# A change to a kernel

A Trainium2 kernel in raw Bass. Each change is traced through the code before it is run; then its result is given, and at the end why.

## The inputs

From the reference program:

~~~python
kernel_name = 'mk_dlrm_tower_d1_rec_r8_4f7285'
~~~

The reference program's inputs, by name, type and shape:

~~~text
r_dense_features: float32 [2048, 128]
ids: int32 [2048, 26]
tbl_0: float32 [1250, 128]
tbl_1: float32 [125000, 128]
tbl_2: float32 [1250, 128]
tbl_3: float32 [1000, 128]
tbl_4: float32 [1250, 128]
tbl_5: float32 [1000, 128]
tbl_6: float32 [1250, 128]
tbl_7: float32 [1250, 128]
tbl_8: float32 [1250, 128]
tbl_9: float32 [1250, 128]
tbl_10: float32 [1000, 128]
tbl_11: float32 [1250, 128]
tbl_12: float32 [1000, 128]
tbl_13: float32 [12500, 128]
tbl_14: float32 [1250, 128]
tbl_15: float32 [1000, 128]
tbl_16: float32 [1000, 128]
tbl_17: float32 [1250, 128]
tbl_18: float32 [1000, 128]
tbl_19: float32 [12500, 128]
tbl_20: float32 [12500, 128]
tbl_21: float32 [1250, 128]
tbl_22: float32 [1250, 128]
tbl_23: float32 [12500, 128]
tbl_24: float32 [12500, 128]
tbl_25: float32 [12500, 128]
W_top1: float32 [607, 512]
b_top1: float32 [512]
W_top2: float32 [512, 256]
b_top2: float32 [256]
W_top3: float32 [256, 1]
~~~

## The kernel

This version passes the check below.

~~~python
import concourse.bass as bass
from concourse import mybir
from contextlib import ExitStack
P = 128
QUAD = 32
def dlrm_tower_kernel(nc, dense, ids, tables, W1, b1, W2, b2, W3, y):
    fp32 = mybir.dt.float32
    ALU = mybir.AluOpType
    ACT = mybir.ActivationFunctionType
    B, D = dense.shape
    F = len(tables)
    N = F + 1
    H1, H2 = W2.shape
    TILES = B // P
    PAIR_ROWS = N * (N - 1) // 2
    GROUP = 4
    GROUPS = -(-N // GROUP)
    LANES = P // QUAD
    MQ = -(-(N - 1) // LANES)
    UNITS = 4
    UG = P // LANES // UNITS
    BANK = 512
    GB = BANK // P
    HC1, HC2 = H1 // P, H2 // P
    def columns(q):
        return min(MQ, N - 1 - MQ * q)
    def rows_of_chunk(mm):
        return QUAD * sum(mm < columns(q) for q in range(LANES))
    def pair_row(n, m):
        return D + n * (2 * N - n - 1) // 2 + (m - n - 1)
    def group_size(k):
        return min(GROUP, N - GROUP * k)
    pair_runs = []
    for n in range(N - 1):
        for q in range(LANES):
            lo = max(0, n - MQ * q)
            if lo < columns(q):
                pair_runs.append((n, lo, columns(q), q))
    ctx = ExitStack()
    with ctx:
        def sb(name, shape, dt=fp32):
            return ctx.enter_context(nc.sbuf_tensor(name, shape, dt))
        def pb(name, shape):
            return ctx.enter_context(nc.psum_tensor(name, shape, fp32))
        def sem(name):
            return ctx.enter_context(nc.semaphore(name))
        idx = sb("idx", [P, 2, F], mybir.dt.int32)
        ident = sb("ident", [P, P])
        w_dense = sb("w_dense", [D, H1])
        w_dense2 = sb("w_dense2", [D, H1])
        w_pair = sb("w_pair", [P, MQ, H1])
        w2_sb = sb("w2_sb", [P, HC1, H2])
        w3_sb = sb("w3_sb", [P, HC2])
        b1_sb = sb("b1_sb", [P, HC1])
        b2_sb = sb("b2_sb", [P, HC2])
        emb = sb("emb", [P, 2, N, D])
        featT = sb("featT", [D, 2, P, QUAD])
        denseT = sb("denseT", [D, 2, P])
        pairs = sb("pairs", [P, 2, MQ, P])
        h1 = sb("h1", [P, 2, HC1, P])
        h2 = sb("h2", [P, 2, HC2, P])
        y_sb = sb("y_sb", [P, TILES])
        ps_t = pb("ps_t", [P, 2, GROUP, P])
        ps_g = pb("ps_g", [P, 2, UG, P])
        ps_m = pb("ps_m", [P, 2, BANK])
        s_wd, s_wp, s_w2 = (sem(n) for n in ("s_wd", "s_wp", "s_w2"))
        s_gather = [[sem(f"s_gather{b}_{k}") for k in range(GROUPS)] for b in range(2)]
        s_idx = [sem(f"s_idx{b}") for b in range(2)]
        s_dense = [sem(f"s_dense{b}") for b in range(2)]
        s_open = sem("s_open")
        s_out = sem("s_out")
        s_ident0, s_ident, s_zero, s_zero_feat, s_wsum = (
            sem(n) for n in ("s_ident0", "s_ident", "s_zero", "s_zero_feat", "s_wsum"))
        s_tr, s_gram, s_p1, s_p2, s_py = (sem(n) for n in ("s_tr", "s_gram", "s_p1", "s_p2", "s_py"))
        s_tr_v, s_tr_a, s_dt = sem("s_tr_v"), sem("s_tr_a"), sem("s_dt")
        s_gram_v, s_gram_a = sem("s_gram_v"), sem("s_gram_a")
        s_h1_v, s_h1_a, s_h2_v, s_h2_a, s_y = (
            sem(n) for n in ("s_h1_v", "s_h1_a", "s_h2_v", "s_h2_a", "s_y"))
        block = ctx.enter_context(nc.Block())
        dense_t = dense.rearrange("(p t) d -> t p d", t=TILES)
        ids_t = ids.rearrange("(p t) f -> t p f", t=TILES)
        def unit_move(b, u, j, q):
            c = columns(q)
            m0 = (N - 1) * j + MQ * q
            s0 = u * UG * LANES + j
            return (pairs[QUAD * q:QUAD * (q + 1), b, 0:c, s0:s0 + LANES * (UG - 1) + 1:LANES]
                    .rearrange("p m g -> p g m"),
                    ps_g[QUAD * j:QUAD * (j + 1), u % 2, :, m0:m0 + c])
        def both_tiles(eng, tile):
            for b in range(2):
                tile(0, b, True)
            with eng.Fori(1, TILES // 2) as i:
                for b in range(2):
                    tile(i, b, False)
        @block.sync
        def _(sp):
            def load_tile(i, b):
                sp.dma_start(idx[:, b, :], ids_t[2 * i + b]).then_inc(s_idx[b], 16)
                sp.dma_start(emb[:, b, 0, :], dense_t[2 * i + b]).then_inc(s_dense[b], 16)
            for b in range(2):
                load_tile(0, b)
            sp.dma_start(w_dense[:], W1[0:D, :]).then_inc(s_wd, 16)
            sp.dma_start(w_dense2[:], W1[D + PAIR_ROWS:D + PAIR_ROWS + D, :]).then_inc(s_wd, 16)
            sp.dma_start(w2_sb[:], W2.rearrange("(c p) n -> p c n", p=P)).then_inc(s_w2, 16)
            with nc.allow_non_contiguous_dma(reason="bias and last-layer vectors, 4 bytes a partition"):
                sp.dma_start(b1_sb[:], b1.rearrange("(c p) -> p c", p=P)).then_inc(s_w2, 16)
                sp.dma_start(b2_sb[:], b2.rearrange("(c p) -> p c", p=P)).then_inc(s_w2, 16)
                sp.dma_start(w3_sb[:], W3.rearrange("(c p) o -> p (c o)", p=P)).then_inc(s_w2, 16)
            sp.wait_ge(s_zero, 1)
            for n, lo, hi, q in pair_runs:
                r = pair_row(n, 1 + MQ * q + lo)
                part = QUAD * q + n
                sp.dma_start(w_pair[part:part + 1, lo:hi, :],
                             W1[r:r + hi - lo, :].rearrange("(a r) h -> a r h", a=1)).then_inc(s_wp, 16)
            with sp.Fori(1, TILES // 2) as i:
                for b in range(2):
                    sp.wait_ge(s_tr, (2 * i + b - 1) * GROUPS)
                    load_tile(i, b)
            sp.wait_ge(s_y, TILES)
            sp.dma_start(y.rearrange("(p t) o -> p (t o)", t=TILES), y_sb[:]).then_inc(s_out, 16)
            sp.wait_ge(s_out, 16)
        @block.gpsimd
        def _(pool):
            def tile(i, b, first):
                t = 2 * i + b
                pool.wait_ge(s_idx[b], 16 * (i + 1))
                pool.sem_inc(s_open, 1)
                for k in range(GROUPS):
                    for n in range(max(1, GROUP * k), GROUP * k + group_size(k)):
                        pool.indirect_dma_start(
                            emb[:, b, n, :], None, tables[n - 1][:, :],
                            bass.IndirectOffsetOnAxis(ap=idx[:, b, n - 1:n], axis=0),
                        ).then_inc(s_gather[b][k], 16)
            pool.wait_ge(s_ident0, 1)
            pool.affine_select(out=ident[:], in_=ident[:], compare_op=ALU.not_equal, fill=1.0, base=0,
                               pattern=[[-1, P]], channel_multiplier=1).then_inc(s_ident, 1)
            both_tiles(pool, tile)
        @block.vector
        def _(dve):
            nc.vector.memset(w_pair[:], 0.0).then_inc(s_zero, 1)
            nc.vector.memset(featT[:, :, :, N:QUAD], 0.0).then_inc(s_zero_feat, 1)
            nc.vector.memset(ident[:], 0.0).then_inc(s_ident0, 1)
            dve.wait_ge(s_wd, 32)
            nc.vector.tensor_tensor(w_dense[:], w_dense[:], w_dense2[:], ALU.add).then_inc(s_wsum, 1)
            dve.wait_ge(s_w2, 64)
            def tile(i, b, first):
                t = 2 * i + b
                for k in range(GROUPS):
                    if (GROUPS * b + k) % 2 == 0:
                        if not first:
                            dve.wait_ge(s_p1, HC1 * (t - 1))
                        dve.wait_ge(s_tr, t * GROUPS + k + 1)
                        if k == 0:
                            nc.vector.tensor_copy(denseT[:, b, :], ps_t[:, GROUPS * b % 2, 0, :]).then_inc(s_dt, 1)
                        g = group_size(k)
                        nc.vector.tensor_copy(
                            featT[:, b, :, GROUP * k:GROUP * k + g].rearrange("p s f -> p f s"),
                            ps_t[:, (GROUPS * b + k) % 2, 0:g, :]).then_inc(s_tr_v, 1)
                for u in range(UNITS):
                    dve.wait_ge(s_gram, t * UNITS + u + 1)
                    for j in (0, 1):
                        for q in range(LANES):
                            nc.vector.tensor_copy(*unit_move(b, u, j, q)).then_inc(s_gram_v, 1)
                for c in range(1, HC1, 2):
                    dve.wait_ge(s_p1, HC1 * t + c + 1)
                    if not first:
                        dve.wait_ge(s_p2, HC2 * (t - 1))
                    nc.vector.tensor_scalar(h1[:, b, c, :], ps_m[:, 1, 0:P], b1_sb[:, c:c + 1], 0.0,
                                            ALU.add, ALU.max).then_inc(s_h1_v, 1)
                dve.wait_ge(s_p2, HC2 * t + 2)
                nc.vector.tensor_scalar(h2[:, b, 1, :], ps_m[:, 1, 0:P], b2_sb[:, 1:2], 0.0,
                                        ALU.add, ALU.max).then_inc(s_h2_v, 1)
            both_tiles(dve, tile)
        @block.scalar
        def _(act):
            act.wait_ge(s_w2, 64)
            def tile(i, b, first):
                t = 2 * i + b
                for k in range(GROUPS):
                    if (GROUPS * b + k) % 2 == 1:
                        if not first:
                            act.wait_ge(s_p1, HC1 * (t - 1))
                        act.wait_ge(s_tr, t * GROUPS + k + 1)
                        if k == 0:
                            nc.scalar.copy(denseT[:, b, :], ps_t[:, GROUPS * b % 2, 0, :]).then_inc(s_dt, 1)
                        g = group_size(k)
                        nc.scalar.copy(
                            featT[:, b, :, GROUP * k:GROUP * k + g].rearrange("p s f -> p f s"),
                            ps_t[:, (GROUPS * b + k) % 2, 0:g, :]).then_inc(s_tr_a, 1)
                for u in range(UNITS):
                    act.wait_ge(s_gram, t * UNITS + u + 1)
                    for j in (2, 3):
                        for q in range(LANES):
                            nc.scalar.copy(*unit_move(b, u, j, q)).then_inc(s_gram_a, 1)
                for c in range(0, HC1, 2):
                    act.wait_ge(s_p1, HC1 * t + c + 1)
                    if not first:
                        act.wait_ge(s_p2, HC2 * (t - 1))
                    nc.scalar.activation(h1[:, b, c, :], ps_m[:, 0, 0:P], ACT.Relu,
                                         bias=b1_sb[:, c:c + 1]).then_inc(s_h1_a, 1)
                act.wait_ge(s_p2, HC2 * t + 1)
                nc.scalar.activation(h2[:, b, 0, :], ps_m[:, 0, 0:P], ACT.Relu,
                                     bias=b2_sb[:, 0:1]).then_inc(s_h2_a, 1)
                act.wait_ge(s_py, t + 1)
                nc.scalar.copy(y_sb[:, bass.ds(t, 1)], ps_m[:, 0, 0:1]).then_inc(s_y, 1)
            both_tiles(act, tile)
        @block.tensor
        def _(pe):
            pe.wait_ge(s_ident, 1)
            def transposes(i, b, first):
                t = 2 * i + b
                for k in range(GROUPS):
                    kk = GROUPS * b + k
                    if kk >= 2 or not first:
                        pe.wait_ge(s_tr_v if kk % 2 == 0 else s_tr_a, i * GROUPS + kk // 2)
                    if k == 2:
                        pe.wait_ge(s_dt, t + 1)
                    landed = group_size(k) - (k == 0)
                    if k == 0:
                        pe.wait_ge(s_dense[b], 16 * (i + 1))
                    pe.wait_ge(s_gather[b][k], 16 * landed * (i + 1))
                    for x in range(group_size(k)):
                        last = nc.tensor.transpose(ps_t[:, kk % 2, x, :], emb[:, b, GROUP * k + x, :], ident[:])
                    last.then_inc(s_tr, 1)
            def tile(i, b, first):
                t = 2 * i + b
                transposes(i, b, first)
                pe.wait_ge(s_tr_v, i * GROUPS + (GROUPS * b + GROUPS + 1) // 2)
                pe.wait_ge(s_tr_a, i * GROUPS + (GROUPS * b + GROUPS) // 2)
                for u in range(UNITS):
                    if u >= 2 or not (first and b == 0):
                        pe.wait_ge(s_gram_v, (t * UNITS + u - 1) * 2 * LANES)
                        pe.wait_ge(s_gram_a, (t * UNITS + u - 1) * 2 * LANES)
                    for g in range(UG):
                        s0 = (u * UG + g) * LANES
                        last = nc.tensor.matmul(ps_g[:, u % 2, g, 0:LANES * (N - 1)],
                                                featT[:, b, s0:s0 + LANES, :],
                                                featT[:, b, s0:s0 + LANES, 1:N], start=True, stop=True)
                    last.then_inc(s_gram, 1)
                if first and b == 0:
                    pe.wait_ge(s_wsum, 1)
                    pe.wait_ge(s_wp, 16 * len(pair_runs))
                    pe.wait_ge(s_w2, 64)
                pe.wait_ge(s_dt, t + 1)
                pe.wait_ge(s_gram_v, (t + 1) * UNITS * 2 * LANES)
                pe.wait_ge(s_gram_a, (t + 1) * UNITS * 2 * LANES)
                for c in range(HC1):
                    if c >= 2:
                        pe.wait_ge(s_h1_v if c % 2 else s_h1_a, HC1 // 2 * t + c // 2)
                    elif not (first and b == 0):
                        pe.wait_ge(s_h2_v if c % 2 else s_y, t)
                    cols = slice(c * P, (c + 1) * P)
                    nc.tensor.matmul(ps_m[:, c % 2, 0:P], w_dense[:, cols], denseT[:, b, :], start=True, stop=False)
                    for mm in range(MQ):
                        rows = rows_of_chunk(mm)
                        last = nc.tensor.matmul(ps_m[:, c % 2, 0:P], w_pair[0:rows, mm, cols], pairs[0:rows, b, mm, :],
                                                start=False, stop=(mm == MQ - 1))
                    last.then_inc(s_p1, 1)
                pe.wait_ge(s_h1_a, HC1 // 2 * (t + 1))
                pe.wait_ge(s_h1_v, HC1 // 2 * (t + 1))
                for c2 in range(HC2):
                    for c in range(HC1):
                        last = nc.tensor.matmul(ps_m[:, c2, 0:P], w2_sb[:, c, c2 * P:(c2 + 1) * P], h1[:, b, c, :],
                                                start=(c == 0), stop=(c == HC1 - 1))
                    last.then_inc(s_p2, 1)
                pe.wait_ge(s_h2_a, t + 1)
                pe.wait_ge(s_h2_v, t + 1)
                for c2 in range(HC2):
                    last = nc.tensor.matmul(ps_m[:, 0, 0:1], h2[:, b, c2, :], w3_sb[:, c2:c2 + 1],
                                            start=(c2 == 0), stop=(c2 == HC2 - 1))
                last.then_inc(s_py, 1)
            both_tiles(pe, tile)
_F = 26
_INS = (['r_dense_features', 'ids'] + [f'tbl_{f}' for f in range(_F)]
        + ['W_top1', 'b_top1', 'W_top2', 'b_top2', 'W_top3'])
def kernel(**inputs):
    import numpy as _np
    import concourse.bacc as _bacc
    from concourse import mybir as _mybir
    from concourse.bass_utils import run_bass_kernel_spmd as _run
    nc = _bacc.Bacc("TRN2", target_bir_lowering=False, num_devices=1)
    arrays, args = {}, []
    for name in _INS:
        a = _np.ascontiguousarray(inputs[name])
        arrays[f"in_{name}_dram"] = a
        args.append(nc.dram_tensor(f"in_{name}_dram", a.shape, _mybir.dt.from_np(a.dtype), kind="ExternalInput").ap())
    batch = inputs['r_dense_features'].shape[0]
    out = nc.dram_tensor("out_0_dram", (batch, 1), _mybir.dt.float32, kind="ExternalOutput").ap()
    dlrm_tower_kernel(nc, args[0], args[1], args[2:2 + _F], *args[2 + _F:], out)
    r = _run(nc, [arrays], core_ids=[0])
    return r.results[0]["out_0_dram"]
~~~

## The check

Each version is built for the chip and then run in the instruction-level simulator with its race detector on. The run must end, and the outputs must be finite and agree with the reference within bounds. A version can fail by a data race, a semaphore race, a deadlock, NaN or inf, wrong values, a read of memory that it has not written, or a refusal by the build. The simulator fills memory that was never written with NaN and refuses most reads of bytes that still belong to an earlier tile.

## Change 1, to the kernel above

~~~diff
--- before.py
+++ after.py
@@ -4,7 +4,7 @@
 P = 128
 QUAD = 32
 def dlrm_tower_kernel(nc, dense, ids, tables, W1, b1, W2, b2, W3, y):
-    fp32 = mybir.dt.float32
+    fp32, fp32r, fp16, i32 = mybir.dt.float32, mybir.dt.float32r, mybir.dt.float16, mybir.dt.int32
     ALU = mybir.AluOpType
     ACT = mybir.ActivationFunctionType
     B, D = dense.shape
@@ -12,30 +12,57 @@
     N = F + 1
     H1, H2 = W2.shape
     TILES = B // P
+    PAIRS = TILES // 2
     PAIR_ROWS = N * (N - 1) // 2
-    GROUP = 4
-    GROUPS = -(-N // GROUP)
     LANES = P // QUAD
     MQ = -(-(N - 1) // LANES)
     UNITS = 4
     UG = P // LANES // UNITS
     BANK = 512
-    GB = BANK // P
     HC1, HC2 = H1 // P, H2 // P
+    LOOKUP = (13, 16, 19, 4, 6, 11, 17)
+    GROUPS = ((0, 1, 2, 3), (7, 8, 9, 10), (20, 21, 22, 23), (24, 25, 26, 5), (12, 15, 18, 14))
+    NG, GROUP, NL = len(GROUPS), len(GROUPS[0]), len(LOOKUP)
+    assert sorted(LOOKUP + sum(GROUPS, ())) == list(range(N)) and GROUPS[0][0] == 0
+    ROWS = tables[LOOKUP[0] - 1].shape[0]
+    assert all(tables[n - 1].shape[0] == ROWS for n in LOOKUP)
+    LC = -(-ROWS // P)
+    LP = ROWS // LC
+    assert LP * LC == ROWS
+    JOBS = [tuple(range(x, min(x + 2, NL))) for x in range(0, NL, 2)]
+    NJ = len(JOBS)
+    OHB = 4
+    def runs(features):
+        out, a = [], 0
+        while a < len(features):
+            e = a + 1
+            step = features[e] - features[a] if e < len(features) else 1
+            while e < len(features) and step > 0 and features[e] - features[e - 1] == step:
+                e += 1
+            out.append((a, features[a], features[e - 1] + 1, step if e > a + 1 else 1, e - a))
+            a = e
+        return out
     def columns(q):
         return min(MQ, N - 1 - MQ * q)
     def rows_of_chunk(mm):
         return QUAD * sum(mm < columns(q) for q in range(LANES))
     def pair_row(n, m):
         return D + n * (2 * N - n - 1) // 2 + (m - n - 1)
-    def group_size(k):
-        return min(GROUP, N - GROUP * k)
     pair_runs = []
     for n in range(N - 1):
         for q in range(LANES):
             lo = max(0, n - MQ * q)
             if lo < columns(q):
                 pair_runs.append((n, lo, columns(q), q))
+    def uses_of(jobs):
+        first = [("T", 0, k) for k in range(NG)]
+        second = [("T", 1, k) for k in range(NG)]
+        if not jobs:
+            return first + second
+        return first + [("J", 0)] + second + [("J", g) for g in range(1, NJ)]
+    PRO = [("J", g) for g in range(NJ)]
+    STEADY = len(uses_of(True))
+    assert len(PRO) % 2 == 0 and STEADY % 2 == 0
     ctx = ExitStack()
     with ctx:
         def sb(name, shape, dt=fp32):
@@ -44,8 +71,8 @@
             return ctx.enter_context(nc.psum_tensor(name, shape, fp32))
         def sem(name):
             return ctx.enter_context(nc.semaphore(name))
-        idx = sb("idx", [P, 2, F], mybir.dt.int32)
         ident = sb("ident", [P, P])
+        ident16 = sb("ident16", [P, P], fp16)
         w_dense = sb("w_dense", [D, H1])
         w_dense2 = sb("w_dense2", [D, H1])
         w_pair = sb("w_pair", [P, MQ, H1])
@@ -53,223 +80,448 @@
         w3_sb = sb("w3_sb", [P, HC2])
         b1_sb = sb("b1_sb", [P, HC1])
         b2_sb = sb("b2_sb", [P, HC2])
-        emb = sb("emb", [P, 2, N, D])
+        stage = sb("stage", [LP, 3, LC * D])
+        tab_h = sb("tab_h", [LP, NL, LC, D])
+        tab_l = sb("tab_l", [LP, NL, LC, D])
+        row_i = sb("row_i", [LP, LC], i32)
+        row = sb("row", [LP, LC])
+        ids_all = sb("ids_all", [P, TILES, F], i32)
+        ids16 = sb("ids16", [P, NL, TILES], fp16)
+        onehot = sb("onehot", [LP, OHB, LC, 2 * P])
+        stash = sb("stash", [D, NL, 2 * P])
+        idx = sb("idx", [P, 2, F], i32)
+        emb = sb("emb", [P, 2, NG, GROUP, D])
         featT = sb("featT", [D, 2, P, QUAD])
         denseT = sb("denseT", [D, 2, P])
-        pairs = sb("pairs", [P, 2, MQ, P])
-        h1 = sb("h1", [P, 2, HC1, P])
-        h2 = sb("h2", [P, 2, HC2, P])
+        pairs = sb("pairs", [P, MQ, P])
+        h1 = sb("h1", [P, HC1, P])
+        h2 = sb("h2", [P, HC2, P])
         y_sb = sb("y_sb", [P, TILES])
-        ps_t = pb("ps_t", [P, 2, GROUP, P])
+        ps_t = pb("ps_t", [P, 2, BANK])
         ps_g = pb("ps_g", [P, 2, UG, P])
-        ps_m = pb("ps_m", [P, 2, BANK])
-        s_wd, s_wp, s_w2 = (sem(n) for n in ("s_wd", "s_wp", "s_w2"))
-        s_gather = [[sem(f"s_gather{b}_{k}") for k in range(GROUPS)] for b in range(2)]
+        ps_m = pb("ps_m", [P, BANK])
+        ps_id = pb("ps_id", [P, 2, 2 * P])
+        s_wd, s_wp, s_w2, s_ids = sem("s_wd"), sem("s_wp"), sem("s_w2"), sem("s_ids")
+        s_stage = [sem(f"s_stage{x}") for x in range(3)]
+        s_gather = [[sem(f"s_gather{b}_{k}") for k in range(NG)] for b in range(2)]
         s_idx = [sem(f"s_idx{b}") for b in range(2)]
         s_dense = [sem(f"s_dense{b}") for b in range(2)]
         s_open = sem("s_open")
         s_out = sem("s_out")
-        s_ident0, s_ident, s_zero, s_zero_feat, s_wsum = (
-            sem(n) for n in ("s_ident0", "s_ident", "s_zero", "s_zero_feat", "s_wsum"))
+        s_zero, s_zero_feat, s_ident0, s_ident, s_ident16, s_row0, s_row, s_ids16, s_wsum = (
+            sem(n) for n in ("s_zero", "s_zero_feat", "s_ident0", "s_ident", "s_ident16", "s_row0", "s_row",
+                             "s_ids16", "s_wsum"))
+        s_tab_h, s_tab_l = sem("s_tab_h"), sem("s_tab_l")
         s_tr, s_gram, s_p1, s_p2, s_py = (sem(n) for n in ("s_tr", "s_gram", "s_p1", "s_p2", "s_py"))
-        s_tr_v, s_tr_a, s_dt = sem("s_tr_v"), sem("s_tr_a"), sem("s_dt")
+        s_id, s_looked = sem("s_id"), sem("s_looked")
+        s_use_v, s_use_a, s_dt = sem("s_use_v"), sem("s_use_a"), sem("s_dt")
+        s_onehot, s_placed = sem("s_onehot"), sem("s_placed")
         s_gram_v, s_gram_a = sem("s_gram_v"), sem("s_gram_a")
-        s_h1_v, s_h1_a, s_h2_v, s_h2_a, s_y = (
-            sem(n) for n in ("s_h1_v", "s_h1_a", "s_h2_v", "s_h2_a", "s_y"))
+        s_h1, s_h2, s_y = sem("s_h1"), sem("s_h2"), sem("s_y")
         block = ctx.enter_context(nc.Block())
         dense_t = dense.rearrange("(p t) d -> t p d", t=TILES)
         ids_t = ids.rearrange("(p t) f -> t p f", t=TILES)
-        def unit_move(b, u, j, q):
+        def unit_move(u, j, q):
             c = columns(q)
             m0 = (N - 1) * j + MQ * q
             s0 = u * UG * LANES + j
-            return (pairs[QUAD * q:QUAD * (q + 1), b, 0:c, s0:s0 + LANES * (UG - 1) + 1:LANES]
+            return (pairs[QUAD * q:QUAD * (q + 1), 0:c, s0:s0 + LANES * (UG - 1) + 1:LANES]
                     .rearrange("p m g -> p g m"),
                     ps_g[QUAD * j:QUAD * (j + 1), u % 2, :, m0:m0 + c])
-        def both_tiles(eng, tile):
-            for b in range(2):
-                tile(0, b, True)
-            with eng.Fori(1, TILES // 2) as i:
-                for b in range(2):
-                    tile(i, b, False)
+        def group_moves(bank, b, k):
+            return [(featT[:, b, :, f0:end:step].rearrange("p s f -> p f s"),
+                     ps_t[:, bank, a * P:(a + n) * P].rearrange("p (f s) -> p f s", s=P))
+                    for a, f0, end, step, n in runs(GROUPS[k])]
+        def stash_moves(b):
+            return [(featT[:, b, :, f0:end:step].rearrange("p s f -> p f s"),
+                     stash[:, a:a + n, b * P:(b + 1) * P])
+                    for a, f0, end, step, n in runs(LOOKUP)]
+        def job_move(bank, g):
+            n = len(JOBS[g])
+            return (stash[:, JOBS[g][0]:JOBS[g][0] + n, :].rearrange("p x s -> p (x s)"),
+                    ps_t[:, bank, 0:n * 2 * P])
+        def all_pairs(eng, pair):
+            pair(0, True, True)
+            with eng.Fori(1, PAIRS - 1) as i:
+                pair(i, False, True)
+            pair(PAIRS - 1, False, False)
+        def place(use, i, jobs):
+            p = uses_of(jobs).index(use)
+            return p % 2, len(PRO) // 2 + STEADY // 2 * i + p // 2
+        def transposed(i, b, k):
+            return (2 * i + b) * NG + k + 1
+        def looked_up(g, r):
+            return NL * r + JOBS[g][-1] + 1
         @block.sync
         def _(sp):
             def load_tile(i, b):
                 sp.dma_start(idx[:, b, :], ids_t[2 * i + b]).then_inc(s_idx[b], 16)
-                sp.dma_start(emb[:, b, 0, :], dense_t[2 * i + b]).then_inc(s_dense[b], 16)
-            for b in range(2):
-                load_tile(0, b)
+                sp.dma_start(emb[:, b, 0, 0, :], dense_t[2 * i + b]).then_inc(s_dense[b], 16)
+            def load_table(x):
+                if x >= 3:
+                    sp.wait_ge(s_tab_h, x - 2)
+                    sp.wait_ge(s_tab_l, x - 2)
+                sp.dma_start(stage[:, x % 3, :],
+                             tables[LOOKUP[x] - 1].rearrange("(p c) d -> p (c d)", c=LC)).then_inc(s_stage[x % 3], 16)
+            load_tile(0, 0)
+            sp.dma_start(ids_all[:], ids.rearrange("(p t) f -> p t f", t=TILES)).then_inc(s_ids, 16)
+            load_table(0)
+            load_table(1)
+            load_tile(0, 1)
+            load_table(2)
             sp.dma_start(w_dense[:], W1[0:D, :]).then_inc(s_wd, 16)
             sp.dma_start(w_dense2[:], W1[D + PAIR_ROWS:D + PAIR_ROWS + D, :]).then_inc(s_wd, 16)
+            sp.wait_ge(s_zero, 1)
+            share = -(-len(pair_runs) // (NL - 3))
+            for z, (n, lo, hi, q) in enumerate(pair_runs):
+                r = pair_row(n, 1 + MQ * q + lo)
+                part = QUAD * q + n
+                sp.dma_start(w_pair[part:part + 1, lo:hi, :],
+                             W1[r:r + hi - lo, :].rearrange("(a r) h -> a r h", a=1)).then_inc(s_wp, 16)
+                if z % share == share // 2:
+                    load_table(3 + z // share)
             sp.dma_start(w2_sb[:], W2.rearrange("(c p) n -> p c n", p=P)).then_inc(s_w2, 16)
             with nc.allow_non_contiguous_dma(reason="bias and last-layer vectors, 4 bytes a partition"):
                 sp.dma_start(b1_sb[:], b1.rearrange("(c p) -> p c", p=P)).then_inc(s_w2, 16)
                 sp.dma_start(b2_sb[:], b2.rearrange("(c p) -> p c", p=P)).then_inc(s_w2, 16)
                 sp.dma_start(w3_sb[:], W3.rearrange("(c p) o -> p (c o)", p=P)).then_inc(s_w2, 16)
-            sp.wait_ge(s_zero, 1)
-            for n, lo, hi, q in pair_runs:
-                r = pair_row(n, 1 + MQ * q + lo)
-                part = QUAD * q + n
-                sp.dma_start(w_pair[part:part + 1, lo:hi, :],
-                             W1[r:r + hi - lo, :].rearrange("(a r) h -> a r h", a=1)).then_inc(s_wp, 16)
-            with sp.Fori(1, TILES // 2) as i:
+            def pair(i, jobs):
                 for b in range(2):
-                    sp.wait_ge(s_tr, (2 * i + b - 1) * GROUPS)
+                    sp.wait_ge(s_tr, transposed(i - 1, b, NG - 1))
                     load_tile(i, b)
+            with sp.Fori(1, PAIRS) as i:
+                pair(i, True)
             sp.wait_ge(s_y, TILES)
             sp.dma_start(y.rearrange("(p t) o -> p (t o)", t=TILES), y_sb[:]).then_inc(s_out, 16)
             sp.wait_ge(s_out, 16)
         @block.gpsimd
         def _(pool):
-            def tile(i, b, first):
-                t = 2 * i + b
-                pool.wait_ge(s_idx[b], 16 * (i + 1))
-                pool.sem_inc(s_open, 1)
-                for k in range(GROUPS):
-                    for n in range(max(1, GROUP * k), GROUP * k + group_size(k)):
-                        pool.indirect_dma_start(
-                            emb[:, b, n, :], None, tables[n - 1][:, :],
-                            bass.IndirectOffsetOnAxis(ap=idx[:, b, n - 1:n], axis=0),
-                        ).then_inc(s_gather[b][k], 16)
+            pool.memset(ident[:], 0.0).then_inc(s_ident0, 1)
             pool.wait_ge(s_ident0, 1)
             pool.affine_select(out=ident[:], in_=ident[:], compare_op=ALU.not_equal, fill=1.0, base=0,
                                pattern=[[-1, P]], channel_multiplier=1).then_inc(s_ident, 1)
-            both_tiles(pool, tile)
+            pool.iota(row_i[:], pattern=[[1, LC]], base=0, channel_multiplier=LC).then_inc(s_row0, 1)
+            pool.memset(w_pair[:], 0.0).then_inc(s_zero, 1)
+            def tile(i, b):
+                pool.wait_ge(s_idx[b], 16 * (i + 1))
+                pool.sem_inc(s_open, 1)
+                for k in range(NG):
+                    for x, n in enumerate(GROUPS[k]):
+                        if n:
+                            pool.indirect_dma_start(
+                                emb[:, b, k, x, :], None, tables[n - 1][:, :],
+                                bass.IndirectOffsetOnAxis(ap=idx[:, b, n - 1:n], axis=0),
+                            ).then_inc(s_gather[b][k], 16)
+            for b in range(2):
+                tile(0, b)
+            with pool.Fori(1, PAIRS) as i:
+                for b in range(2):
+                    tile(i, b)
         @block.vector
         def _(dve):
-            nc.vector.memset(w_pair[:], 0.0).then_inc(s_zero, 1)
             nc.vector.memset(featT[:, :, :, N:QUAD], 0.0).then_inc(s_zero_feat, 1)
-            nc.vector.memset(ident[:], 0.0).then_inc(s_ident0, 1)
-            dve.wait_ge(s_wd, 32)
-            nc.vector.tensor_tensor(w_dense[:], w_dense[:], w_dense2[:], ALU.add).then_inc(s_wsum, 1)
-            dve.wait_ge(s_w2, 64)
-            def tile(i, b, first):
+            dve.wait_ge(s_row0, 1)
+            nc.vector.tensor_copy(row[:], row_i[:]).then_inc(s_row, 1)
+            dve.wait_ge(s_ident, 1)
+            nc.vector.tensor_copy(ident16[:], ident[:]).then_inc(s_ident16, 1)
+            dve.wait_ge(s_ids, 16)
+            for x, n in enumerate(LOOKUP):
+                nc.vector.tensor_copy(ids16[:, x, :], ids_all[:, :, n - 1]).then_inc(s_ids16, 1)
+            dve.wait_ge(s_row, 1)
+            def one_hots(x, r):
+                dve.wait_ge(s_id, NJ * r + x // 2 + 1)
+                before = NL * r + x - OHB + 1 if x >= OHB else NL * (r - 1) + (x + OHB if x + OHB < NL else x) + 1
+                if x >= OHB or not (isinstance(r, int) and r == 0):
+                    dve.wait_ge(s_looked, before)
+                for c in range(LC):
+                    last = nc.vector.tensor_scalar(onehot[:, x % OHB, c, :].bitcast(fp32r), ps_id[0:LP, x % 2, :],
+                                                   row[:, c:c + 1], None, ALU.is_equal)
+                last.then_inc(s_onehot, 1)
+            def evacuate(use, i, jobs):
+                bank, _ = place(use, i, jobs)
+                if bank:
+                    return
+                if use[0] == "J":
+                    dve.wait_ge(s_looked, looked_up(use[1], i + 1))
+                    dve.wait_ge(s_placed, 2 * (i + 1))
+                    nc.vector.tensor_copy(*job_move(0, use[1])).then_inc(s_use_v, 1)
+                    return
+                _, b, k = use
+                dve.wait_ge(s_tr, transposed(i, b, k))
+                if k == 0:
+                    nc.vector.tensor_copy(denseT[:, b, :], ps_t[:, 0, 0:P]).then_inc(s_dt, 1)
+                for move in group_moves(0, b, k):
+                    last = nc.vector.tensor_copy(*move)
+                last.then_inc(s_use_v, 1)
+            def gram(i, b, units):
                 t = 2 * i + b
-                for k in range(GROUPS):
-                    if (GROUPS * b + k) % 2 == 0:
-                        if not first:
-                            dve.wait_ge(s_p1, HC1 * (t - 1))
-                        dve.wait_ge(s_tr, t * GROUPS + k + 1)
-                        if k == 0:
-                            nc.vector.tensor_copy(denseT[:, b, :], ps_t[:, GROUPS * b % 2, 0, :]).then_inc(s_dt, 1)
-                        g = group_size(k)
-                        nc.vector.tensor_copy(
-                            featT[:, b, :, GROUP * k:GROUP * k + g].rearrange("p s f -> p f s"),
-                            ps_t[:, (GROUPS * b + k) % 2, 0:g, :]).then_inc(s_tr_v, 1)
-                for u in range(UNITS):
+                for u in units:
                     dve.wait_ge(s_gram, t * UNITS + u + 1)
                     for j in (0, 1):
                         for q in range(LANES):
-                            nc.vector.tensor_copy(*unit_move(b, u, j, q)).then_inc(s_gram_v, 1)
-                for c in range(1, HC1, 2):
-                    dve.wait_ge(s_p1, HC1 * t + c + 1)
-                    if not first:
-                        dve.wait_ge(s_p2, HC2 * (t - 1))
-                    nc.vector.tensor_scalar(h1[:, b, c, :], ps_m[:, 1, 0:P], b1_sb[:, c:c + 1], 0.0,
-                                            ALU.add, ALU.max).then_inc(s_h1_v, 1)
-                dve.wait_ge(s_p2, HC2 * t + 2)
-                nc.vector.tensor_scalar(h2[:, b, 1, :], ps_m[:, 1, 0:P], b2_sb[:, 1:2], 0.0,
-                                        ALU.add, ALU.max).then_inc(s_h2_v, 1)
-            both_tiles(dve, tile)
+                            last = nc.vector.tensor_copy(*unit_move(u, j, q))
+                    last.then_inc(s_gram_v, 1)
+            for g in range(NJ):
+                for x in JOBS[g]:
+                    one_hots(x, 0)
+                for x in JOBS[g]:
+                    dve.wait_ge(s_stage[x % 3], 16 * (x // 3 + 1))
+                    dve.wait_ge(s_tab_h, x + 1)
+                    nc.vector.tensor_tensor(tab_l[:, x].rearrange("p c d -> p (c d)").bitcast(fp32r), stage[:, x % 3, :],
+                                            tab_h[:, x].rearrange("p c d -> p (c d)"), ALU.subtract).then_inc(s_tab_l, 1)
+                if g % 2:
+                    dve.wait_ge(s_looked, looked_up(g - 1, 0))
+                    nc.vector.tensor_copy(*job_move(0, g - 1)).then_inc(s_use_v, 1)
+            dve.wait_ge(s_wd, 32)
+            nc.vector.tensor_tensor(w_dense[:], w_dense[:], w_dense2[:], ALU.add).then_inc(s_wsum, 1)
+            def pair(i, first, jobs):
+                if jobs:
+                    one_hots(0, i + 1)
+                    one_hots(1, i + 1)
+                for k in range(NG):
+                    evacuate(("T", 0, k), i, jobs)
+                if jobs:
+                    one_hots(2, i + 1)
+                    one_hots(3, i + 1)
+                    evacuate(("J", 0), i, jobs)
+                gram(i, 0, range(UNITS))
+                if jobs:
+                    one_hots(4, i + 1)
+                    one_hots(5, i + 1)
+                for k in range(NG):
+                    evacuate(("T", 1, k), i, jobs)
+                if jobs:
+                    evacuate(("J", 1), i, jobs)
+                    one_hots(6, i + 1)
+                gram(i, 1, (0, 1))
+                if jobs:
+                    evacuate(("J", 2), i, jobs)
+                gram(i, 1, (2, 3))
+                if jobs:
+                    evacuate(("J", 3), i, jobs)
+            all_pairs(dve, pair)
         @block.scalar
         def _(act):
+            for x in range(NL):
+                act.wait_ge(s_stage[x % 3], 16 * (x // 3 + 1))
+                nc.scalar.copy(tab_h[:, x].rearrange("p c d -> p (c d)").bitcast(fp32r),
+                               stage[:, x % 3, :]).then_inc(s_tab_h, 1)
+                if x % 4 == 3:
+                    g = x // 2
+                    act.wait_ge(s_looked, looked_up(g, 0))
+                    nc.scalar.copy(*job_move(1, g)).then_inc(s_use_a, 1)
+            if NL % 4 != 0:
+                act.wait_ge(s_looked, looked_up(NJ - 1, 0))
+                nc.scalar.copy(*job_move(1, NJ - 1)).then_inc(s_use_a, 1)
             act.wait_ge(s_w2, 64)
-            def tile(i, b, first):
+            def evacuate(use, i, jobs):
+                bank, _ = place(use, i, jobs)
+                if not bank:
+                    return
+                if use[0] == "J":
+                    act.wait_ge(s_looked, looked_up(use[1], i + 1))
+                    act.wait_ge(s_placed, 2 * (i + 1))
+                    nc.scalar.copy(*job_move(1, use[1])).then_inc(s_use_a, 1)
+                    return
+                _, b, k = use
+                act.wait_ge(s_tr, transposed(i, b, k))
+                if k == 0:
+                    nc.scalar.copy(denseT[:, b, :], ps_t[:, 1, 0:P]).then_inc(s_dt, 1)
+                for move in group_moves(1, b, k):
+                    last = nc.scalar.copy(*move)
+                last.then_inc(s_use_a, 1)
+            def gram(i, b, units):
                 t = 2 * i + b
-                for k in range(GROUPS):
-                    if (GROUPS * b + k) % 2 == 1:
-                        if not first:
-                            act.wait_ge(s_p1, HC1 * (t - 1))
-                        act.wait_ge(s_tr, t * GROUPS + k + 1)
-                        if k == 0:
-                            nc.scalar.copy(denseT[:, b, :], ps_t[:, GROUPS * b % 2, 0, :]).then_inc(s_dt, 1)
-                        g = group_size(k)
-                        nc.scalar.copy(
-                            featT[:, b, :, GROUP * k:GROUP * k + g].rearrange("p s f -> p f s"),
-                            ps_t[:, (GROUPS * b + k) % 2, 0:g, :]).then_inc(s_tr_a, 1)
-                for u in range(UNITS):
+                for u in units:
                     act.wait_ge(s_gram, t * UNITS + u + 1)
                     for j in (2, 3):
                         for q in range(LANES):
-                            nc.scalar.copy(*unit_move(b, u, j, q)).then_inc(s_gram_a, 1)
-                for c in range(0, HC1, 2):
-                    act.wait_ge(s_p1, HC1 * t + c + 1)
-                    if not first:
-                        act.wait_ge(s_p2, HC2 * (t - 1))
-                    nc.scalar.activation(h1[:, b, c, :], ps_m[:, 0, 0:P], ACT.Relu,
-                                         bias=b1_sb[:, c:c + 1]).then_inc(s_h1_a, 1)
-                act.wait_ge(s_p2, HC2 * t + 1)
-                nc.scalar.activation(h2[:, b, 0, :], ps_m[:, 0, 0:P], ACT.Relu,
-                                     bias=b2_sb[:, 0:1]).then_inc(s_h2_a, 1)
+                            last = nc.scalar.copy(*unit_move(u, j, q))
+                    last.then_inc(s_gram_a, 1)
+            def relu1(t):
+                act.wait_ge(s_p1, t + 1)
+                for c in range(HC1):
+                    last = nc.scalar.activation(h1[:, c, :], ps_m[:, c * P:(c + 1) * P], ACT.Relu,
+                                                bias=b1_sb[:, c:c + 1])
+                last.then_inc(s_h1, 1)
+            def relu2(t):
+                act.wait_ge(s_p2, t + 1)
+                for c in range(HC2):
+                    last = nc.scalar.activation(h2[:, c, :], ps_m[:, c * P:(c + 1) * P], ACT.Relu,
+                                                bias=b2_sb[:, c:c + 1])
+                last.then_inc(s_h2, 1)
+            def take_y(t):
                 act.wait_ge(s_py, t + 1)
-                nc.scalar.copy(y_sb[:, bass.ds(t, 1)], ps_m[:, 0, 0:1]).then_inc(s_y, 1)
-            both_tiles(act, tile)
+                nc.scalar.copy(y_sb[:, bass.ds(t, 1)], ps_m[:, HC2 * P:HC2 * P + 1]).then_inc(s_y, 1)
+            def pair(i, first, jobs):
+                act.wait_ge(s_use_v, len(PRO) // 2 + STEADY // 2 * i)
+                act.wait_ge(s_use_a, len(PRO) // 2 + STEADY // 2 * i)
+                if not first:
+                    act.wait_ge(s_gram, 2 * i * UNITS)
+                for b in range(2):
+                    for move in stash_moves(b):
+                        last = nc.scalar.copy(*move)
+                    last.then_inc(s_placed, 1)
+                if not first:
+                    relu1(2 * i - 1)
+                for k in range(NG):
+                    evacuate(("T", 0, k), i, jobs)
+                if not first:
+                    relu2(2 * i - 1)
+                if jobs:
+                    evacuate(("J", 0), i, jobs)
+                if not first:
+                    take_y(2 * i - 1)
+                gram(i, 0, range(UNITS))
+                relu1(2 * i)
+                for k in range(NG):
+                    evacuate(("T", 1, k), i, jobs)
+                relu2(2 * i)
+                if jobs:
+                    evacuate(("J", 1), i, jobs)
+                take_y(2 * i)
+                gram(i, 1, (0, 1))
+                if jobs:
+                    evacuate(("J", 2), i, jobs)
+                gram(i, 1, (2, 3))
+                if jobs:
+                    evacuate(("J", 3), i, jobs)
+            all_pairs(act, pair)
+            relu1(TILES - 1)
+            relu2(TILES - 1)
+            take_y(TILES - 1)
         @block.tensor
         def _(pe):
-            pe.wait_ge(s_ident, 1)
-            def transposes(i, b, first):
-                t = 2 * i + b
-                for k in range(GROUPS):
-                    kk = GROUPS * b + k
-                    if kk >= 2 or not first:
-                        pe.wait_ge(s_tr_v if kk % 2 == 0 else s_tr_a, i * GROUPS + kk // 2)
-                    if k == 2:
-                        pe.wait_ge(s_dt, t + 1)
-                    landed = group_size(k) - (k == 0)
+            pe.wait_ge(s_ident16, 1)
+            pe.wait_ge(s_ids16, NL)
+            def spread_ids(g, r):
+                if g >= 1 or not (isinstance(r, int) and r == 0):
+                    pe.wait_ge(s_onehot, NL * r + JOBS[g][0])
+                for x in JOBS[g]:
+                    for b in range(2):
+                        last = nc.tensor.matmul(ps_id[:, x % 2, b * P:(b + 1) * P],
+                                                ids16[:, x, bass.ds(2 * r + b, 1)].to_broadcast([P, P]),
+                                                ident16[:], start=True, stop=True)
+                last.then_inc(s_id, 1)
+            def lookup(g, r, bank, freed):
+                if not (isinstance(freed, int) and freed == 0):
+                    pe.wait_ge(s_use_a if bank else s_use_v, freed)
+                for x in JOBS[g]:
+                    if isinstance(r, int) and r == 0:
+                        pe.wait_ge(s_tab_h, x + 1)
+                        pe.wait_ge(s_tab_l, x + 1)
+                    pe.wait_ge(s_onehot, NL * r + x + 1)
+                    out = ps_t[:, bank, x % 2 * 2 * P:(x % 2 + 1) * 2 * P]
+                    for c in range(LC):
+                        for part in (tab_h, tab_l):
+                            last = nc.tensor.matmul(out, part[:, x, c, :].bitcast(fp32r),
+                                                    onehot[:, x % OHB, c, :].bitcast(fp32r),
+                                                    start=(c == 0 and part is tab_h),
+                                                    stop=(c == LC - 1 and part is tab_l))
+                    last.then_inc(s_looked, 1)
+            def job(g, i):
+                bank, freed = place(("J", g), i, True)
+                lookup(g, i + 1, bank, freed)
+            def transposes(i, b, jobs):
+                for k in range(NG):
+                    bank, freed = place(("T", b, k), i, jobs)
+                    pe.wait_ge(s_use_a if bank else s_use_v, freed)
                     if k == 0:
                         pe.wait_ge(s_dense[b], 16 * (i + 1))
-                    pe.wait_ge(s_gather[b][k], 16 * landed * (i + 1))
-                    for x in range(group_size(k)):
-                        last = nc.tensor.transpose(ps_t[:, kk % 2, x, :], emb[:, b, GROUP * k + x, :], ident[:])
+                    pe.wait_ge(s_gather[b][k], 16 * (GROUP - (k == 0)) * (i + 1))
+                    for x in range(GROUP):
+                        last = nc.tensor.transpose(ps_t[:, bank, x * P:(x + 1) * P], emb[:, b, k, x, :], ident[:])
                     last.then_inc(s_tr, 1)
-            def tile(i, b, first):
+            def gram(i, b, units, jobs):
                 t = 2 * i + b
-                transposes(i, b, first)
-                pe.wait_ge(s_tr_v, i * GROUPS + (GROUPS * b + GROUPS + 1) // 2)
-                pe.wait_ge(s_tr_a, i * GROUPS + (GROUPS * b + GROUPS) // 2)
-                for u in range(UNITS):
-                    if u >= 2 or not (first and b == 0):
-                        pe.wait_ge(s_gram_v, (t * UNITS + u - 1) * 2 * LANES)
-                        pe.wait_ge(s_gram_a, (t * UNITS + u - 1) * 2 * LANES)
+                if units[0] == 0:
+                    for k in (NG - 2, NG - 1):
+                        bank, freed = place(("T", b, k), i, jobs)
+                        pe.wait_ge(s_use_a if bank else s_use_v, freed + 1)
+                    pe.wait_ge(s_placed, t + 1)
+                    if isinstance(t, int) and t == 0:
+                        pe.wait_ge(s_zero_feat, 1)
+                for u in units:
+                    if not isinstance(t, int) or t * UNITS + u >= 2:
+                        pe.wait_ge(s_gram_v, t * UNITS + u - 1)
+                        pe.wait_ge(s_gram_a, t * UNITS + u - 1)
                     for g in range(UG):
                         s0 = (u * UG + g) * LANES
                         last = nc.tensor.matmul(ps_g[:, u % 2, g, 0:LANES * (N - 1)],
                                                 featT[:, b, s0:s0 + LANES, :],
                                                 featT[:, b, s0:s0 + LANES, 1:N], start=True, stop=True)
                     last.then_inc(s_gram, 1)
-                if first and b == 0:
+            def layer1(t, b):
+                if isinstance(t, int) and t == 0:
                     pe.wait_ge(s_wsum, 1)
                     pe.wait_ge(s_wp, 16 * len(pair_runs))
                     pe.wait_ge(s_w2, 64)
+                else:
+                    pe.wait_ge(s_y, t)
                 pe.wait_ge(s_dt, t + 1)
-                pe.wait_ge(s_gram_v, (t + 1) * UNITS * 2 * LANES)
-                pe.wait_ge(s_gram_a, (t + 1) * UNITS * 2 * LANES)
+                pe.wait_ge(s_gram_v, (t + 1) * UNITS)
+                pe.wait_ge(s_gram_a, (t + 1) * UNITS)
                 for c in range(HC1):
-                    if c >= 2:
-                        pe.wait_ge(s_h1_v if c % 2 else s_h1_a, HC1 // 2 * t + c // 2)
-                    elif not (first and b == 0):
-                        pe.wait_ge(s_h2_v if c % 2 else s_y, t)
                     cols = slice(c * P, (c + 1) * P)
-                    nc.tensor.matmul(ps_m[:, c % 2, 0:P], w_dense[:, cols], denseT[:, b, :], start=True, stop=False)
+                    nc.tensor.matmul(ps_m[:, cols], w_dense[:, cols], denseT[:, b, :], start=True, stop=False)
                     for mm in range(MQ):
                         rows = rows_of_chunk(mm)
-                        last = nc.tensor.matmul(ps_m[:, c % 2, 0:P], w_pair[0:rows, mm, cols], pairs[0:rows, b, mm, :],
+                        last = nc.tensor.matmul(ps_m[:, cols], w_pair[0:rows, mm, cols], pairs[0:rows, mm, :],
                                                 start=False, stop=(mm == MQ - 1))
-                    last.then_inc(s_p1, 1)
-                pe.wait_ge(s_h1_a, HC1 // 2 * (t + 1))
-                pe.wait_ge(s_h1_v, HC1 // 2 * (t + 1))
+                last.then_inc(s_p1, 1)
+            def layer2(t):
+                pe.wait_ge(s_h1, t + 1)
                 for c2 in range(HC2):
                     for c in range(HC1):
-                        last = nc.tensor.matmul(ps_m[:, c2, 0:P], w2_sb[:, c, c2 * P:(c2 + 1) * P], h1[:, b, c, :],
-                                                start=(c == 0), stop=(c == HC1 - 1))
-                    last.then_inc(s_p2, 1)
-                pe.wait_ge(s_h2_a, t + 1)
-                pe.wait_ge(s_h2_v, t + 1)
+                        last = nc.tensor.matmul(ps_m[:, c2 * P:(c2 + 1) * P], w2_sb[:, c, c2 * P:(c2 + 1) * P],
+                                                h1[:, c, :], start=(c == 0), stop=(c == HC1 - 1))
+                last.then_inc(s_p2, 1)
+            def layer3(t):
+                pe.wait_ge(s_h2, t + 1)
                 for c2 in range(HC2):
-                    last = nc.tensor.matmul(ps_m[:, 0, 0:1], h2[:, b, c2, :], w3_sb[:, c2:c2 + 1],
+                    last = nc.tensor.matmul(ps_m[:, HC2 * P:HC2 * P + 1], h2[:, c2, :], w3_sb[:, c2:c2 + 1],
                                             start=(c2 == 0), stop=(c2 == HC2 - 1))
                 last.then_inc(s_py, 1)
-            both_tiles(pe, tile)
+            spread_ids(0, 0)
+            for g in range(NJ):
+                if g + 1 < NJ:
+                    spread_ids(g + 1, 0)
+                lookup(g, 0, g % 2, g // 2)
+            def pair(i, first, jobs):
+                if jobs:
+                    spread_ids(0, i + 1)
+                if not first:
+                    layer1(2 * i - 1, 1)
+                transposes(i, 0, jobs)
+                if jobs:
+                    spread_ids(1, i + 1)
+                if not first:
+                    layer2(2 * i - 1)
+                if jobs:
+                    job(0, i)
+                if not first:
+                    layer3(2 * i - 1)
+                gram(i, 0, range(UNITS), jobs)
+                if jobs:
+                    spread_ids(2, i + 1)
+                layer1(2 * i, 0)
+                transposes(i, 1, jobs)
+                if jobs:
+                    spread_ids(3, i + 1)
+                layer2(2 * i)
+                if jobs:
+                    job(1, i)
+                layer3(2 * i)
+                gram(i, 1, (0, 1), jobs)
+                if jobs:
+                    job(2, i)
+                gram(i, 1, (2, 3), jobs)
+                if jobs:
+                    job(3, i)
+            all_pairs(pe, pair)
+            layer1(TILES - 1, 1)
+            layer2(TILES - 1)
+            layer3(TILES - 1)
 _F = 26
 _INS = (['r_dense_features', 'ids'] + [f'tbl_{f}' for f in range(_F)]
         + ['W_top1', 'b_top1', 'W_top2', 'b_top2', 'W_top3'])
~~~

### Trace

1. The hunks in order.
- Header: new dtype names, `LOOKUP`, `GROUPS`, `JOBS`, `runs`, `uses_of`.
- Buffers: adds `stage`, `tab_h`, `tab_l`, `ids_all`, `ids16`, `onehot`, `stash`, `ident16`, `row`. `pairs`, `h1` and `h2` lose their second copy. `ps_t` keeps two banks, `ps_m` becomes one, `ps_id` is new.
- Semaphores: adds `s_stage`, `s_tab_*`, `s_id`, `s_looked`, `s_use_*`, `s_onehot`, `s_placed`. The layer and gram semaphores now count whole tiles or units.
- Helpers: `group_moves`, `stash_moves`, `job_move`, `all_pairs`, `place`.
- SP: table loads between the `w_pair` loads. Pool: memsets, `iota`, fewer gathers. DVE: one-hots, low halves, bank 0. ACT: high halves, bank 1, stash moves, all relus. PE: id spread, lookups, layers delayed by one tile.

2. Space. PSUM: `ps_t` 2 banks, `ps_g` 2*8*128*4 = 8 KiB = 4, `ps_m` 1, `ps_id` 2*256*4 = 2 KiB = 1, so 8 exactly. SBUF depends on `ROWS`. With D=128, H1=512 and LC=8 the large buffers are `onehot` 32 KiB, `tab_h`+`tab_l` 56, `featT` 32, `emb` 20, `w_pair` 14 and `stage` 12. With the rest this is near 192 KiB, below the 208 KiB usable. That holds only for tables of about 1000 rows.

3. Feature lists. `LOOKUP` {4,6,11,13,16,17,19} and the 20 in `GROUPS` cover 0..26. `runs((24,25,26,5))` gives (0,24,27,1,3) and (3,5,6,1,1). `runs((12,15,18,14))` gives 12:19:3 and 14. `runs(LOOKUP)` gives 13:20:3, 4:7:2 and 11:18:6. Every column 0..26 of `featT` is written once, and columns 27..31 by the memset, awaited by `pe.wait_ge(s_zero_feat, 1)` before the first gram.

4. Lookup arithmetic. `spread_ids` computes sum_k ids[k]*ident[k,n] = ids[n] on every partition. `iota` gives p*LC+c, matching `"(p c) d -> p (c d)"`. The one-hot matmul therefore yields table[id, d] as [d, sample], the layout of `stash`. fp16 is exact to 2048, enough for LC up to 16. `tab_h` and `onehot` are written as fp32r, and `tab_l` holds the rounded remainder, so the sum keeps nearly fp32 precision. Contraction uses only LP partitions on both sides. `ids16` is full after `s_ids16` reaches 7, and its copies follow `dve.wait_ge(s_ids, 16)`.

5. Does the prologue deadlock? NJ=4, jobs (0,1),(2,3),(4,5),(6). `pair_runs` has 7+14+21+26 = 68 entries and share is 17, so tables 3..6 load at z=8,25,42,59. Load 3 needs `s_tab_h`, `s_tab_l` >= 1. ACT copies table 0 at once; DVE does low half 0 after one-hots 0,1, which need only the first spread. PE runs spread 0, 1, lookup 0, spread 2, lookup 1, spread 3, lookups 2, 3. ACT stops after table 3 for `s_looked` 4; lookup 1 needs one-hots 2,3 and low halves up to 3, all produced without ACT going further. DVE then evacuates job 0 (`s_use_v` 1), which lookup 2 awaits. One-hot 6 needs `s_looked` 3 and `s_id` 4; spread 3 needs `s_onehot` 6, and both are available. ACT takes jobs 1 and 3. It ends with two uses per bank.

6. `stage` reuse: load x waits for x-2 high and low copies, exactly the readers of x-3. Each semaphore has one load in flight, and its waits are 16, 32 and, for `s_stage[0]` alone, 48.

7. Bank rotation. A steady pair has 14 uses: T0 at 0..4, J0 5, T1 6..10, J1..J3 at 11..13. `place` returns 2+7i+p//2. For J2 (p=12) bank 0 had p=0,2,4,6,8,10, which is 6. For J3 bank 1 had six. In the last pair T1 starts at p=5, bank 1, with two earlier uses, and 5//2=2. DVE handles only bank 0 and ACT only bank 1, so no collision is seen.

8. Can `s_dt` be met by the wrong increment, since T1,0 moves to ACT in the last pair? ACT increments only after `s_tr` for T1,0, and PE issues that transpose after `layer1(2i, 0)` has passed `s_dt` >= 2i+1. The order is fixed, so no semaphore race.

9. `ps_id` is one bank for both halves. Could PE write one while DVE reads the other? `pe.wait_ge(s_onehot, NL * r + JOBS[g][0])` requires every earlier one-hot to be finished, and for g=0 all seven of the previous round. DVE waits for the whole job's `s_id`. This closes it.

10. `onehot` has 4 slots. For x=0 in round r the former user is x=4 of r-1, and the wait is 7(r-1)+5. For x=2 it is 7(r-1)+7; for x=3 it is 7(r-1)+4, since slot 3 is used once per round. For x=4,5,6 the waits are 7r+1, 7r+2, 7r+3. All match the last reader.

11. `stash`: J0 of the next round could overwrite data not yet placed. Both engines wait `s_placed` 2(i+1) first. ACT reads `stash` after `s_use_v` and `s_use_a` reach 2+7i, which also guards its own write-to-read. ACT writes both halves of `featT` at pair start after `s_gram` 8i, the end of all grams through tile 2i-1. DVE passed the same count in its previous `gram`.

12. Single `pairs`: DVE and ACT write tile t+1 only after a gram increment PE issues after `layer1(t)`. The Trainium skill, on TensorE, states that MATMULs complete in program order, so that read is done. `h1`: `relu1(t+1)` awaits `layer1(t+1)`, issued after `layer2(t)`. `h2` is guarded likewise by `s_p2`. `denseT[:,1]` is rewritten after an `s_tr` issued behind `layer1(2i-1, 1)`.

13. `ps_m`: layer 2 overwrites columns 0..255 only after `s_h1`, incremented on the last of the four activations. The Trainium skill describes ScalarE and VectorE queues as strict FIFO, so the last one stands for its predecessors. Layer 3 writes column 256 after `s_h2`, and the next layer 1 waits `s_y` t. Accumulation groups run one after another, so a `start=True` in the same bank destroys no open sum.

14. Steady-pair cycles. PE order: spread 0, L1, T0, spread 1, L2, J0, L3, gram 0, spread 2, L1, T1, spread 3, L2, J1, L3, gram, J2, gram, J3. ACT takes relu1, T0, relu2, J0, y, gram, relu1, T1, relu2, J1, y, gram, J3: the same order. DVE one-hots 2,3 need spread 1, which follows T0, already evacuated. One-hots 4,5 need J0 and spread 2, both ahead. One-hot 6 needs J1 and spread 3; J1 needs relu1 from ACT, not DVE's later gram moves. No cycle appears.

15. Unit reuse in `ps_g`: the wait t*4+u-1 covers unit t*4+u-2. Gathers: 48 for k=0 and 64 otherwise per tile; SP reloads `idx` and dense only after the tile's last transpose, which itself awaited the gathers. Pool's `ident` write-to-read is guarded by `s_ident0`, `row` by `s_row0`, `w_pair` by `s_zero`.

16. Weighing: no ordering fault or wrong index was found. What remains is build risk: the fp32r operands on LP partitions, the step-0 stationary operand at a register offset and the many register-valued waits. The riskiest access is the one-hot read of shared bank `ps_id`, closed by the `s_onehot` wait in `spread_ids`. The forecast is a pass.

Verdict before the run: it passes the check (chance of passing: 80 in 100).

### Result

The version passed the check.

## Why change 1 passed

A near version failed with a data race:

~~~text
RaceCondition: Single-core race (core 0)
READ(stash) without proper synchronization with prior op WRITE(stash) which is Activation instruction #9, but this READ is only synchronized with Activation instructions through #8.
Prior Instruction I-1069 : ACT TensorCopy wait:S[s_looked]>=7 out=[dt.float32@stash_set+1536:[[1792, 128], [1, 256]]] in=[dt.float32@ps_t_set+512:[[1024, 128], [1, 256]]]  update:S[s_use_a]++1
Current Instruction I-1074 : ACT TensorCopy out=[dt.float32@featT_set+11:[[8192, 128], [6, 2], [32, 128]]] in=[dt.float32@stash_set+1280:[[1792, 128], [256, 2], [1, 128]]]  update:S[s_placed]++1
~~~

From that version to this one:

~~~diff
--- before.py
+++ after.py
@@ -356,4 +356,5 @@
             def pair(i, first, jobs):
                 act.wait_ge(s_use_v, len(PRO) // 2 + STEADY // 2 * i)
+                act.wait_ge(s_use_a, len(PRO) // 2 + STEADY // 2 * i)
                 if not first:
                     act.wait_ge(s_gram, 2 * i * UNITS)
~~~

The easiest place to break is ACT's move from `stash` into `featT` at the start of `pair`. ACT itself writes part of `stash`: the bank 1 jobs, copied by `job_move(1, g)`. Waiting on `s_use_v` covers DVE's bank 0 jobs but not ACT's own copy of job 3. The line that keeps it right is `act.wait_ge(s_use_a, len(PRO) // 2 + STEADY // 2 * i)`, whose count is 2 for i = 0.

The near version lacks exactly that line. In ACT's prologue come seven table copies and two job copies: tables 0 to 3, job 1, tables 4 to 6, job 3. Job 3 is therefore instruction #9, I-1069, writing `stash` from 1536, which is lookup 6. Its wait `s_looked>=7` orders instructions through #8, the copy of table 6, and nothing orders #9 itself. I-1074 reads two blocks from 1280, lookups 5 and 6, into feature columns 11 and 17.

The deciding rule comes from the message: a later read on the same engine still needs a wait or an explicit drain that covers the writer. The Trainium skill's VectorE page supports it, with a stale ScalarE accumulator output among its measurements. It also says that one intervening DVE op removed the measured staleness. Here other ACT copies lie between, so harm on a chip is unclear and not run.

The trace in hindsight. The pass was forecast for sound reasons. Step 11 decided it: it names the `s_use_v` and `s_use_a` count 2+7i and says it "also guards its own write-to-read", the hazard of the near version. Step 16 ranked `ps_id` as the riskiest access instead, which no run shown bears out.

Step 15 is false in "`row` by `s_row0`": `s_row0` guards `row_i`, and `row` is guarded by `dve.wait_ge(s_row, 1)`.

Step 2's space sum rested on `ROWS` and LC=8. The pass settles the build doubts of step 16: fp32r operands, the step-0 stationary operand and the register-valued waits.

To carry over. When several engines fill one buffer and one of them then reads it, check that the reader's waits cover the last write of every writer, its own included, where an explicit drain serves too.
